# A change to a kernel

A Trainium2 kernel in raw Bass. Each change is traced through the code before it is run; then its result is given, and at the end why.

## The inputs

From the reference program:

~~~python
kernel_name = 'mk_lm_tower_d1_tok_ids1024_r4_8efcdd'
~~~

The reference program's inputs, by name, type and shape:

~~~text
x: int32 [1, 2048]
L0_tok_weight: float32 [32000, 256]
L0_attn_wq: float32 [256, 256]
L0_attn_wk: float32 [256, 256]
L0_attn_wv: float32 [256, 256]
L0_attn_out_w: float32 [256, 256]
L0_attn_out_b: float32 [256]
L0_ffn_Wr: float32 [256, 8]
L0_ffn_br: float32 [8]
L0_ffn_W_up: float32 [4, 256, 682]
L0_ffn_b_up: float32 [4, 682]
L0_ffn_W_down: float32 [8, 682, 256]
L0_ffn_b_down: float32 [8, 256]
~~~

## The kernel

This version passes the check below. Parts that the changes do not touch are left out, as marked.

~~~python
import concourse.bass as bass
from concourse import mybir
from contextlib import ExitStack
P = 128
S, D, H, DH = 2048, 256, 16, 16
VOCAB = 32000
E, F, GS = 8, 682, 2
NT = S // P
NC, CW = 4, 512
TC = NT // NC
K2 = D // P
EPS = 1e-5
PER_EXPERT = S // E
FT = -(-F // P)
FL = F - (FT - 1) * P
TW = 2000
TABLE_COLS = VOCAB * D // P
NCHUNK = TABLE_COLS // TW
RING = 8
AUX = 14
ALIBI = 12
KROWS = AUX + 6 * DH
Q_PART = [0, 0, 0, 1, 1, 2]
K_PART = [0, 1, 2, 0, 1, 0]
GH = 4
PAIRS = H // GH // 2
UNITS = 2 * sum(4 * c + 4 for c in range(NC))
STEPS = UNITS // 2
DIAGS = 2 * 4 * NC
SR, PR = 3, 5
SAFE = 30.0
ROUND_UP = 1.02
RING_CREDIT = RING
PV_CREDIT, EXP_CREDIT = 3, 3
LAG = 2
LEVELS = [28, 24, 20, 16, 12, 8, 4, 0]
def tower_kernel(nc, x, tok_weight, wq, wk, wv, out_w, out_b, Wr, br, W_up, b_up, W_down, b_down,
# ... lines 38 to 41 left out
    ALU = mybir.AluOpType
    ACT = mybir.ActivationFunctionType
    X = mybir.AxisListType.X
    ctx = ExitStack()
    with ctx:
        def sb(name, shape, dt):
            return ctx.enter_context(nc.sbuf_tensor(name, shape, dt))
        def sem(name):
            return ctx.enter_context(nc.semaphore(name))
        region_a = sb("region_a", [P, 16384], fp32)
        region_b = sb("region_b", [P, 12288], fp32)
        probs = sb("probs", [P, PR, 2 * CW], fp32)
        v_all = sb("v_all", [P, NT, H, DH + 1], fp32)
        v_grp = sb("v_grp", [P, 2, NT, GH, DH + 1], fp32)
        attn = sb("attn", [P, NT, D], fp32)
# ... lines 57 to 59 left out
        keep_sb = sb("keep_sb", [P, P], fp32)
# ... lines 61 to 65 left out
        o_sb = sb("o_sb", [P, CW], fp32)
# ... lines 67 to 101 left out
        rinv = small[:, 208:224]
# ... lines 103 to 116 left out
        ps = ctx.enter_context(nc.psum_tensor("ps", [P, 8, 512], fp32))
# ... lines 118 to 154 left out
        slow_in = sem("slow_in")
        slow_pos = sem("slow_pos")
        slow_scores = sem("slow_scores")
        slow_read = sem("slow_read")
        slow_trans = sem("slow_trans")
        slow_step = sem("slow_step")
        slow_shift = sem("slow_shift")
        opnd_in = [sem(f"opnd_in{b}") for b in range(2)]
        recip_step = sem("recip_step")
        pos_copied = sem("pos_copied")
        vg_ready = sem("vg_ready")
        score_done = sem("score_done")
        exp_done = sem("exp_done")
        masked = sem("masked")
        pv_done = sem("pv_done")
        o_copied = sem("o_copied")
        o_trans = sem("o_trans")
        o_normed = sem("o_normed")
# ... lines 173 to 244 left out
        eq_sum = sel[:, 1617:1618]
        sel_sum = sel[:, 1618:1619]
        zero_row = sel[:, 1620:1748]
        resid = sel[:, 1748:1876].rearrange("p (e t) -> p e t", e=E)
        token_sb = sel[:, 1880:1896].bitcast(bf16)
        y_sb = v_grp[:, :, :, :, :].rearrange("p a b c d -> p (a b c d)")[:, 0:1024].rearrange(
            "p (b m d) -> p b m d", b=2, m=2)
        lists = v_grp[:, :, :, :, :].rearrange("p a b c d -> p (a b c d)")[:, 1024:1200]
        list_f = lists[:, 0:80].rearrange("p (n v) -> p n v", n=2 * E)
        list_id = lists[:, 80:96].bitcast(u32)
        list_idf = lists[:, 96:112]
        list_g = lists[:, 112:128]
        block = ctx.enter_context(nc.Block())
        @block.sync
        def _(sp):
            with nc.allow_non_contiguous_dma(reason="a token per partition"):
                sp.dma_start(ids[:, :], x.rearrange("a (t p) -> p (a t)", p=P).bitcast(u32)).then_inc(load_ids, 16)
            sp.dma_start(ident[:, :], identity).then_inc(load_const, 16)
            sp.dma_start(keep_sb[:, :], keep).then_inc(load_const, 16)
            sp.dma_start(head_sb[:, :, :], head_rows).then_inc(load_const, 16)
            sp.dma_start(out_b_row, out_b.rearrange("(a n) -> a n", a=1)).then_inc(load_const, 16)
            sp.dma_start(wr_sb[:, :, :], Wr.rearrange("(k p) e -> p k e", p=P)).then_inc(load_const, 16)
            sp.dma_start(br_row, br.rearrange("(a n) -> a n", a=1)).then_inc(load_const, 16)
            for w, src in enumerate((wq, wk, wv, out_w)):
                sp.dma_start(w_raw[:, w, :, :], src.rearrange("(k p) n -> p k n", p=P)).then_inc(load_w, 16)
            table = tok_weight.rearrange("(p r) d -> p (r d)", p=P)
            with sp.Fori(0, NCHUNK // RING) as it:
                for s in range(RING):
                    sp.wait_ge(table_used, it * RING + s + 1 + RING_CREDIT - RING)
                    sp.dma_start(ring[:, s, :], table[:, bass.ds((it * RING + s) * TW, TW)]).then_inc(table_in[s], 16)
            sp.wait_ge(table_used, NCHUNK + RING_CREDIT)
            sp.dma_start(cos_sb, cos_t).then_inc(rope_in, 16)
# ... lines 277 to 282 left out
            with sp.If(sp.value_load(flag[0:1, 0:1]) != 0):
                sp.dma_start(key_sb, key_pos).then_inc(slow_pos, 16)
                sp.dma_start(q_pos, query_pos).then_inc(slow_pos, 16)
                with sp.Fori(0, PAIRS) as it:
                    for h in range(2 * GH):
                        sp.wait_ge(slow_scores, it * (2 * GH * NT) + h * NT)
                        head = it * (2 * GH) + h
                        sp.dma_start(slow_k[0:AUX, :], aux_k[bass.ds(head, 1), :, :].rearrange("a r n -> (a r) n")).then_inc(slow_in, 16)
                        sp.dma_start(slow_q[0:ALIBI, :], aux_q[bass.ds(head, 1), :, :].rearrange("a r n -> (a r) n")).then_inc(slow_in, 16)
                        sp.dma_start(slow_q[ALIBI:AUX, :], shift_lo[0:2, :]).then_inc(slow_in, 16)
                        for r in range(6):
                            at = AUX + r * DH
                            sp.dma_start(slow_k[at:at + DH, :], parts[h * DH:(h + 1) * DH, 1, K_PART[r], bass.ds(it, 1), :].rearrange("p a n -> p (a n)")).then_inc(slow_in, 16)
                            sp.dma_start(slow_q[at:at + DH, :], parts[h * DH:(h + 1) * DH, 0, Q_PART[r], bass.ds(it, 1), :].rearrange("p a n -> p (a n)")).then_inc(slow_in, 16)
                sp.wait_ge(slow_shift, 1)
                for a in range(2):
# ... lines 299 to 302 left out
            with sp.Fori(0, PAIRS) as it:
                for b in range(2):
                    sp.wait_ge(score_done, it * ((b + 1) * UNITS))
                    for j in range(GH):
                        head = it * (2 * GH) + (b * GH + j)
                        sp.dma_start(opnd[0:AUX, b, 0, j, :], aux_k[bass.ds(head, 1), :, :].rearrange("a r n -> (a r) n")).then_inc(opnd_in[b], 16)
                        sp.dma_start(opnd[0:ALIBI, b, 1, j, :], aux_q[bass.ds(head, 1), :, :].rearrange("a r n -> (a r) n")).then_inc(opnd_in[b], 16)
                        sp.dma_start(opnd[ALIBI:AUX, b, 1, j, :], shifts[:, bass.ds(head, 1), :].rearrange("r a n -> r (a n)")).then_inc(opnd_in[b], 16)
                        p0 = b * GH * DH + j * DH
                        for r in range(6):
                            at = AUX + r * DH
                            sp.dma_start(opnd[at:at + DH, b, 0, j, :], parts[p0:p0 + DH, 1, K_PART[r], bass.ds(it, 1), :].rearrange("p a n -> p (a n)")).then_inc(opnd_in[b], 16)
                            sp.dma_start(opnd[at:at + DH, b, 1, j, :], parts[p0:p0 + DH, 0, Q_PART[r], bass.ds(it, 1), :].rearrange("p a n -> p (a n)")).then_inc(opnd_in[b], 16)
            sp.wait_ge(score_done, (2 * PAIRS - 1) * UNITS)
            for g in range(E // GS):
                sp.dma_start(w_up_sb[:, g, :, :], W_up[g].rearrange("(k p) f -> p k f", p=P)).then_inc(w_up_in, 16)
                with nc.allow_non_contiguous_dma(reason="a bias per partition"):
                    sp.dma_start(b_up_sb[:, g, 0:FT - 1], b_up[g, 0:(FT - 1) * P].rearrange("(t p) -> p t", p=P)).then_inc(w_up_in, 16)
                    sp.dma_start(b_up_sb[0:FL, g, FT - 1:FT], b_up[g, (FT - 1) * P:F].rearrange("(p a) -> p a", a=1)).then_inc(w_up_in, 16)
            sp.wait_ge(opnd_in[0], 16 * 15 * GH * PAIRS)
            sp.wait_ge(opnd_in[1], 16 * 15 * GH * PAIRS)
            for e in range(E):
                sp.dma_start(w_down_sb[:, e, 0:FT - 1, :], W_down[e, 0:(FT - 1) * P, :].rearrange("(t p) d -> p t d", p=P)).then_inc(w_down_in, 16)
# ... lines 326 to 335 left out
            for t in range(NT):
                sp.wait_ge(x2_ready, t + 1)
                sp.dma_start(out_v[:, t, :], attn[:, t, :]).then_inc(h2_out, 16)
                sp.dma_start(x2_v[:, t, :], x2_sb[:, t, :]).then_inc(x2_out, 16)
            sp.wait_ge(h2_out, 16 * NT)
        def scatter(pool, e):
            if e == 0:
                pool.wait_ge(h2_out, 16 * NT)
            else:
                pool.wait_ge(y_out[(e - 1) % 2], 32 * ((e - 1) // 2 + 1))
            for m in range(2):
                pool.wait_ge(y_ready, 2 * e + m + 1)
                pool.indirect_dma_start(out.rearrange("a s d -> (a s) d"), bass.IndirectOffsetOnAxis(ap=list_id[:, 2 * e + m:2 * e + m + 1], axis=0), y_sb[:, e % 2, m, :], None, compute_op=ALU.add).then_inc(y_out[e % 2], 16)
        @block.gpsimd
        def _(pool):
            pool.memset(eps_col, EPS).then_inc(ones_set, 1)
            pool.memset(ones_col, 1.0).then_inc(ones_set, 1)
            pool.memset(ones_row, 1.0).then_inc(ones_set, 1)
            pool.memset(o_sb[:, 0:P], 1.0).then_inc(ones_set, 1)
            pool.wait_ge(load_ids, 16)
            for t in range(NT):
                pool.indirect_dma_start(attn[:, t, :], None, tok_weight, bass.IndirectOffsetOnAxis(ap=ids[:, t:t + 1], axis=0)).then_inc(rows_in, 16)
            pool.wait_ge(w_trans, 4)
            pool.memset(v_all[:, :, :, DH:DH + 1], 1.0).then_inc(v_ones, 1)
            for n in range(2 * NC):
                pool.wait_ge(roped_mul, 2 * n + 2)
                if n >= 2:
                    pool.wait_ge(part_dve, 2 * (n - 2) + 2)
                    pool.wait_ge(squared, n - 1)
                r = rope_f[:, 2 + n % 2, :, :]
                pool.tensor_tensor(out=r[:, 0, :], in0=rope_a[:, 0, :], in1=rope_a[:, 1, :], op=ALU.subtract).then_inc(roped, 1)
                pool.tensor_tensor(out=r[:, 1, :], in0=rope_b[:, 0, :], in1=rope_b[:, 1, :], op=ALU.add).then_inc(roped, 1)
            with pool.Fori(0, PAIRS) as it:
                for b in range(2):
                    if b == 0:
                        pool.wait_ge(v_copied, 2 * NC)
                    pool.wait_ge(pv_done, it * ((b + 1) * STEPS) + PV_CREDIT)
                    pool.tensor_copy(v_grp[:, b, :, :, :], v_all[:, :, bass.ds(it * (2 * GH) + b * GH, GH), :]).then_inc(vg_ready, 1)
            for e in range(E):
                pool.wait_ge(list_ready, e + 1)
                if e == 0:
                    pool.wait_ge(x2_out, 16 * NT)
                if e >= 2:
                    pool.wait_ge(tok_trans, e - 1)
                for m in range(2):
                    pool.indirect_dma_start(tok_rows[:, e % 2, m, :], None, x2_rows, bass.IndirectOffsetOnAxis(ap=list_id[:, 2 * e + m:2 * e + m + 1], axis=0)).then_inc(tok_in[e % 2], 16)
                if e >= 1:
                    scatter(pool, e - 1)
            scatter(pool, E - 1)
            for b in range(2):
                pool.wait_ge(y_out[b], 32 * (E // 2))
        @block.scalar
        def _(act):
            act.wait_ge(w_trans, 4)
            for w in range(4):
                act.activation(w_t[:, w, :, :], ps[:, w, :].rearrange("p (k n) -> p k n", k=K2), ACT.Copy, scale=0.25 if w == 0 else 1.0).then_inc(w_copied, 1)
            with act.Fori(0, NCHUNK // RING) as it:
                for s in range(RING):
                    act.wait_ge(table_in[s], it * 16 + 16)
                    act.activation(ring[:, s, :], ring[:, s, :], ACT.Abs, accum_out=abs_sum[:, bass.ds(it * RING + s, 1)]).then_inc(table_used, 1)
            act.wait_ge(ones_set, 4)
            act.wait_ge(var_ready, 1)
            act.activation(rstd, mv[:, :, 1], ACT.Sqrt, scale=c2, bias=eps_col).then_inc(std_ready, 1)
            act.wait_ge(xn_ready, 1)
            for n in range(NC):
                act.wait_ge(x_trans, n + 1)
                for k in range(K2):
# ... lines 403 to 406 left out
                for a in range(2):
                    t = n * TC + 2 * a
                    act.activation(v_all[:, t:t + 2, :, 0:DH], ps[:, 6 + a, :].rearrange("p (t h d) -> p t h d", t=2, h=H), ACT.Copy).then_inc(v_copied, 1)
                for o in range(2):
                    m = 2 * n + o
                    r = rope_f[:, 2 + m % 2, :, :]
                    e = rope_f[:, m % 2, :, :]
                    sl = slice(n * CW, (n + 1) * CW)
                    act.wait_ge(roped, 2 * m + 2)
                    act.activation(parts[:, o, 0, :, sl], r, ACT.Copy).then_inc(part_act, 1)
                    if m >= 1:
                        act.wait_ge(norm_done, m)
                    act.activation(squares, r, ACT.Square).then_inc(squared, 1)
                    act.wait_ge(part_dve, 2 * m + 1)
                    act.activation(parts[:, o, 1, :, sl], e, ACT.Copy).then_inc(part_act, 1)
            act.wait_ge(bound_in, 1)
            act.activation(norm2, norm2, ACT.Sqrt, scale=kmax[0:H, :]).then_inc(bound_ready, 1)
            with act.Fori(0, PAIRS) as it:
                for b in range(2):
                    u = 0
                    for c in range(NC):
                        for kt in range(4 * c + 4):
                            lo = max(0, kt - 4 * c) * P
                            for _ in range(2):
                                n = b * UNITS + u
                                act.wait_ge(score_done, it * (2 * UNITS) + n + 1)
                                act.wait_ge(pv_done, it * (2 * STEPS) + (n - PR) // 2 + 1 + PV_CREDIT)
                                act.activation(probs[:, n % PR, :].rearrange("p (j n) -> p j n", j=2)[:, :, lo:CW],
                                               ps[:, 2 * (u % SR):2 * (u % SR) + 2, lo:CW], ACT.Exp).then_inc(exp_done, 1)
                                u += 1
            for t in range(NT):
                act.wait_ge(at_trans, t + 1)
                if t >= 1:
                    act.wait_ge(y_done, t)
                act.activation(a_t[:, :, :], ps[:, 0, 0:256].rearrange("p (k n) -> p k n", k=K2), ACT.Copy).then_inc(at_copied, 1)
                act.wait_ge(var2_ready, t + 1)
                act.activation(rstd[:, t:t + 1], mv[:, t, 1:2], ACT.Sqrt, bias=eps_col).then_inc(std2_ready, 1)
                act.wait_ge(x2_trans, t + 1)
# ... lines 445 to 452 left out
            for e in range(E):
                for t in range(FT):
                    n = FL if t == FT - 1 else P
                    act.wait_ge(up_done, e * FT + t + 1)
                    if t == 0 and e >= 2:
                        act.wait_ge(down_done, 2 * (e - 1))
                    if e == 0 and t == 0:
                        act.wait_ge(mid_ones, 1)
                    act.activation(mid[0:n, e % 2, t, :], ps[0:n, 2 + t % 2, 0:256], ACT.Silu, bias=b_up_sb[0:n, e // GS, t:t + 1]).then_inc(mid_ready, 1)
        def expert_tok(dve, e):
            dve.wait_ge(tok_trans, e + 1)
            if e >= 2:
                dve.wait_ge(up_done, (e - 1) * FT)
            dve.tensor_copy(tok_t[:, e % 2, :, :], ps[:, 0, :].rearrange("p (k n) -> p k n", k=K2)).then_inc(tok_copied, 1)
        @block.vector
        def _(dve):
            steps = [0]
            def link(ins):
                steps[0] += 1
                ins.then_inc(dve_step, 1)
                dve.wait_ge(dve_step, steps[0])
            dve.memset(credits[:, 0:1], 0.0).then_inc(table_used, RING_CREDIT)
            dve.memset(credits[:, 1:2], 0.0).then_inc(pv_done, PV_CREDIT)
            dve.memset(credits[:, 2:3], 0.0).then_inc(exp_done, EXP_CREDIT)
            dve.wait_ge(table_used, NCHUNK + RING_CREDIT)
            dve.tensor_reduce(out=total, in_=abs_sum, op=ALU.add, axis=X).then_inc(sums_done, 1)
# ... lines 479 to 503 left out
            for n in range(NC):
                sl = slice(n * CW, (n + 1) * CW)
                for o in range(2):
# ... lines 507 to 511 left out
                    for buf, c_of, s_of in ((rope_a, q1, q2), (rope_b, q2, q1)):
                        dve.tensor_tensor(out=buf[:, 0, :], in0=c_of, in1=cos_sb[:, sl], op=ALU.mult)
                        dve.tensor_tensor(out=buf[:, 1, :], in0=s_of, in1=sin_sb[:, sl], op=ALU.mult).then_inc(roped_mul, 1)
                    r = rope_f[:, 2 + m % 2, :, :]
                    e = rope_f[:, m % 2, :, :]
# ... lines 517 to 521 left out
                    dve.wait_ge(norm_done, m + 1)
                    dst = norm2 if o == 0 else norm2k
                    dve.tensor_copy(dst[:, sl], ps[0:H, o, :]).then_inc(norm_copied, 1)
            dve.wait_ge(norm_copied, 2 * NC)
            link(dve.tensor_reduce(out=kmax[0:H, :], in_=norm2k, op=ALU.max, axis=X))
            dve.tensor_scalar(kmax[0:H, :], kmax[0:H, :], ROUND_UP * ROUND_UP, None, ALU.mult).then_inc(bound_in, 1)
            dve.wait_ge(bound_ready, 1)
            link(dve.tensor_scalar(shift_hi, norm2, -1.0, None, ALU.mult))
            dve.memset(shift_lo, 0.0).then_inc(shift_ready, 1)
            link(dve.tensor_reduce(out=within[0:H, :], in_=norm2, op=ALU.max, axis=X))
            dve.tensor_scalar(within[0:H, :], within[0:H, :], SAFE, None, ALU.is_le).then_inc(within_ready, 1)
            dve.wait_ge(within_sum, 1)
            dve.tensor_scalar(flag[:, :], ps[0:1, 7, 0:1], -1.0, float(H), ALU.mult, ALU.add).then_inc(flag_ready, 1)
            dve.wait_ge(flag_ready, 1)
            with dve.If(dve.value_load(flag[0:1, 0:1]) != 0):
                dve.wait_ge(slow_pos, 32)
                with dve.Fori(0, PAIRS) as it:
                    for h in range(2 * GH):
                        with dve.Fori(0, NT) as t:
                            n = it * (2 * GH * NT) + (t + h * NT)
                            dve.wait_ge(slow_scores, n + 1)
                            dve.wait_ge(slow_read, n * 4)
                            dve.tensor_scalar(slow_s, key_sb, q_pos, -1e30, ALU.is_gt, ALU.mult).then_inc(slow_read, 1)
                            dve.wait_ge(slow_read, n * 4 + 1)
                            dve.tensor_tensor(out=slow_s, in0=slow_s, in1=ps[:, 0:4, :].rearrange("p a n -> p (a n)"), op=ALU.add).then_inc(slow_read, 1)
                            dve.wait_ge(slow_read, n * 4 + 2)
                            dve.tensor_reduce(out=true_max[:, bass.ds(n, 1)], in_=slow_s, op=ALU.max, axis=X).then_inc(slow_read, 1)
                            dve.wait_ge(slow_read, n * 4 + 3)
                            dve.tensor_scalar(q_pos, q_pos, float(P), None, ALU.add).then_inc(slow_read, 1)
                        dve.wait_ge(slow_read, it * (2 * GH * NT * 4) + (h + 1) * NT * 4)
                        dve.tensor_scalar(q_pos, q_pos, -float(S), None, ALU.add).then_inc(slow_step, 1)
                        dve.wait_ge(slow_step, it * (2 * GH) + h + 1)
                dve.wait_ge(slow_trans, 1)
                mt = ps[:, 0, 0:2 * P].rearrange("p (a n) -> p a n", a=2)
                dve.tensor_scalar(max_rows, mt, -1.0, None, ALU.mult).then_inc(slow_step, 1)
                dve.wait_ge(slow_step, H + 1)
                dve.tensor_copy(max_hi, max_rows).then_inc(slow_step, 1)
                dve.wait_ge(slow_step, H + 2)
                dve.tensor_tensor(out=max_lo, in0=max_rows, in1=max_hi, op=ALU.subtract).then_inc(slow_shift, 1)
            with dve.Fori(0, PAIRS) as it:
                for b in range(2):
                    u = d = 0
                    for c in range(NC):
                        def finish(cc, bb, itv):
                            k = bb * NC + cc
                            dve.wait_ge(o_trans, itv * (2 * NC) + k + 1)
                            tr = ps[:, 7, :].rearrange("p (t j d) -> p t j d", t=4, j=GH)
                            dve.reciprocal(rinv.rearrange("p (t j) -> p t j", t=4), tr[:, :, :, DH]).then_inc(recip_step, 1)
                            dve.wait_ge(recip_step, itv * (2 * NC) + k + 1)
                            dst = attn[:, 4 * cc:4 * cc + 4, bass.ds(itv * (2 * GH * DH) + bb * GH * DH, GH * DH)].rearrange("p t (j d) -> p t j d", j=GH)
                            dve.tensor_tensor(out=dst, in0=tr[:, :, :, 0:DH], in1=rinv.rearrange("p (t j a) -> p t j a", t=4, a=1).to_broadcast([P, 4, GH, DH]), op=ALU.mult).then_inc(o_normed, 1)
                        for kt in range(4 * c + 4):
                            for _ in range(2):
                                n = b * UNITS + u
                                if kt >= 4 * c:
                                    lo = (kt - 4 * c) * P
                                    dve.wait_ge(exp_done, it * (2 * UNITS) + n + 1 + EXP_CREDIT)
                                    pv = probs[:, n % PR, :].rearrange("p (j n) -> p j n", j=2)[:, :, lo:lo + P]
                                    dve.tensor_tensor(out=pv, in0=pv, in1=keep_sb[:, :].rearrange("p (a n) -> p a n", a=1).to_broadcast([P, 2, P]), op=ALU.min).then_inc(masked, 1)
                                u += 1
                        k = b * NC + c
                        dve.wait_ge(pv_done, it * (2 * STEPS) + b * STEPS + u // 2 + PV_CREDIT)
                        dve.wait_ge(o_trans, it * (2 * NC) + k)
                        dve.tensor_copy(o_sb[:, :], ps[:, 6, :]).then_inc(o_copied, 1)
                        finish(c, b, it)
            for t in range(NT):
                dve.wait_ge(y_done, t + 1)
                dve.wait_ge(at_copied, t + 1)
                link(dve.scalar_tensor_tensor(out=attn[:, t, :], in0=tern[:, t, :], scalar=cval, in1=ps[:, 1, 0:256], op0=ALU.mult, op1=ALU.add))
                steps[0] += 1
                dve.bn_stats(out=stats[:, t, :], in_=attn[:, t, :]).then_inc(dve_step, 1)
                dve.wait_ge(dve_step, steps[0])
                dve.bn_aggr(out=mv[:, t, :], in_=stats[:, t, :]).then_inc(var2_ready, 1)
                dve.wait_ge(std2_ready, t + 1)
                link(dve.reciprocal(rinv[:, t:t + 1], rstd[:, t:t + 1]))
                link(dve.scalar_tensor_tensor(out=nbias[:, t:t + 1], in0=mv[:, t, 0:1], scalar=-1.0, in1=rinv[:, t:t + 1], op0=ALU.mult, op1=ALU.mult))
                dve.tensor_scalar(x2_sb[:, t, :], attn[:, t, :], rinv[:, t:t + 1], nbias[:, t:t + 1], ALU.mult, ALU.add).then_inc(x2_ready, 1)
                dve.wait_ge(logit_done, t + 1)
                dve.tensor_copy(logits[:, t, :], ps[:, 3, 0:E]).then_inc(logit_copied, 1)
            dve.wait_ge(logit_copied, NT)
            link(dve.tensor_reduce(out=lmax, in_=logits, op=ALU.max, axis=X))
            wide = lambda a: a.rearrange("p (t a) -> p t a", a=1).to_broadcast([P, NT, E])
            dve.tensor_tensor(out=logits, in0=logits, in1=wide(lmax), op=ALU.subtract).then_inc(logit_copied, 1)
            dve.wait_ge(expd, 1)
            link(dve.tensor_reduce(out=lsum, in_=logits, op=ALU.add, axis=X))
            link(dve.reciprocal(lsum, lsum))
            dve.tensor_tensor(out=soft.rearrange("p e t -> p t e"), in0=logits, in1=wide(lsum), op=ALU.mult).then_inc(soft_ready, 1)
            dve.wait_ge(soft_ready, 1)
            dve.tensor_copy(soft_rep.rearrange("p t (e s) -> p t e s", e=E), soft.rearrange("p e (t a) -> p t e a", a=1).to_broadcast([P, NT, E, P // E])).then_inc(soft_ready, 1)
            dve.wait_ge(sel_const, 16 * 5)
            link(dve.tensor_copy(values[:, :, :, 0:2], token_sb.rearrange("p (t a v) -> p t a v", t=NT, a=1).to_broadcast([P, NT, E, 2])))
            vv = values.rearrange("p t e v -> p e t v")
            link(dve.tensor_copy(vv[:, :, :, 2], soft))
# ... lines 615 to 647 left out
            dve.wait_ge(pos_copied, 1)
            def expert_out(e):
                for m in range(2):
                    dve.wait_ge(down_done, 2 * e + m + 1)
                    if e >= 2 and m == 0:
                        dve.wait_ge(y_out[e % 2], 32 * (e // 2))
                    dve.tensor_scalar(y_sb[:, e % 2, m, :], ps[:, 4 + m, 0:256], list_g[:, 2 * e + m:2 * e + m + 1], None, ALU.mult).then_inc(y_ready, 1)
            for e in range(E):
                for t in range(NT):
# ... lines 657 to 677 left out
        def _(pe):
# ... lines 679 to 686 left out
            pe.wait_ge(ones_set, 4)
            pe.matmul(ps[:, 7, 0:1], o_sb[:, 0:P], total, start=True, stop=True).then_inc(total_done, 1)
            pe.wait_ge(xn_ready, 1)
            pe.wait_ge(w_copied, 4)
            def norms(n):
                for o in range(2):
                    pe.wait_ge(squared, 2 * n + o + 1)
                    for k in range(K2):
                        last = pe.matmul(ps[0:H, o, :], head_sb[:, k, :], squares[:, k, :], start=(k == 0), stop=(k == K2 - 1))
                    last.then_inc(norm_done, 1)
            for n in range(NC):
                sl = slice(n * CW, (n + 1) * CW)
                if n >= 1:
# ... lines 700 to 715 left out
                    for k in range(K2):
                        last = pe.matmul(ps[:, 6 + t // 2, (t % 2) * D:(t % 2 + 1) * D], x_t[:, k, (n * TC + t) * P:(n * TC + t + 1) * P], w_t[:, 2, k, :], start=(k == 0), stop=(k == K2 - 1))
                last.then_inc(v_done, 1)
                norms(n)
            pe.wait_ge(norm_copied, 2 * NC)
            pe.wait_ge(v_copied, 2 * NC)
            pe.wait_ge(within_ready, 1)
            pe.matmul(ps[0:1, 7, 0:1], within[0:H, :], ones_col[0:H, :], start=True, stop=True).then_inc(within_sum, 1)
            pe.wait_ge(flag_ready, 1)
            with pe.If(pe.value_load(flag[0:1, 0:1]) != 0):
                with pe.Fori(0, PAIRS) as it:
                    for h in range(2 * GH):
                        pe.wait_ge(slow_in, it * (16 * 15 * 2 * GH) + 16 * 15 * (h + 1))
                        with pe.Fori(0, NT) as t:
                            pe.wait_ge(slow_read, it * (2 * GH * NT * 4) + (t * 4 + h * NT * 4))
                            for a in range(4):
                                last = pe.matmul(ps[:, a, :], slow_q[:, bass.ds(t * P, P)], slow_k[:, a * CW:(a + 1) * CW], start=True, stop=True)
                            last.then_inc(slow_scores, 1)
                pe.wait_ge(slow_read, H * NT * 4)
                for a in range(2):
                    last = pe.transpose(ps[:, 0, a * P:(a + 1) * P], true_max[:, a * P:(a + 1) * P], ident[:, :])
                last.then_inc(slow_trans, 1)
            with pe.Fori(0, PAIRS) as it:
                todo = []
                for b in range(2):
                    u = 0
                    for c in range(NC):
                        for kt in range(4 * c + 4):
                            todo.append((b, c, kt, u))
                            u += 2
                diag_count = [0]
                def scores(b, c, kt, u):
                    lo = max(0, kt - 4 * c) * P
                    if u == 0:
                        pe.wait_ge(opnd_in[b], it * (16 * 15 * GH) + 16 * 15 * GH)
                    for a in range(2):
                        n = b * UNITS + u + a
                        v = u + a
                        last_use = v - SR if v >= SR else -1 - (UNITS - 1 - v) % SR
                        pe.wait_ge(exp_done, it * (2 * UNITS) + b * UNITS + last_use + 1 + EXP_CREDIT)
                        for j in range(2):
                            last = pe.matmul(ps[:, 2 * ((u + a) % SR) + j, lo:CW],
                                             opnd[0:KROWS, b, 0, 2 * a + j, kt * P:(kt + 1) * P],
                                             opnd[0:KROWS, b, 1, 2 * a + j, c * CW + lo:(c + 1) * CW], start=True, stop=True)
                        last.then_inc(score_done, 1)
                def weigh(b, c, kt, u):
                    lo = max(0, kt - 4 * c) * P
                    n = b * UNITS + u
                    k = b * NC + c
                    if u == 0:
                        pe.wait_ge(vg_ready, it * 2 + b + 1)
                    if kt == 0:
                        pe.wait_ge(o_copied, it * (2 * NC) + k)
                    pe.wait_ge(exp_done, it * (2 * UNITS) + n + 2 + EXP_CREDIT)
                    if kt >= 4 * c:
                        diag_count[0] += 2
                        pe.wait_ge(masked, it * (2 * DIAGS) + diag_count[0])
                    for j in range(GH):
                        pv = probs[:, (n + j // 2) % PR, (j % 2) * CW + lo:(j % 2 + 1) * CW]
                        last = pe.matmul(ps[32 * j:32 * j + DH + 1, 6, lo:CW], v_grp[:, b, kt, j, :], pv,
                                         start=(kt == 0), stop=(kt == 4 * c + 3))
                    last.then_inc(pv_done, 1)
                def back(k):
                    pe.wait_ge(o_copied, it * (2 * NC) + k + 1)
                    pe.wait_ge(o_normed, it * (2 * NC) + k)
                    for t in range(4):
                        last = pe.transpose(ps[:, 7, t * P:(t + 1) * P], o_sb[:, t * P:(t + 1) * P], ident[:, :])
                    last.then_inc(o_trans, 1)
                backs = []
                for i in range(len(todo) + LAG):
                    if i < len(todo):
                        scores(*todo[i])
                    if backs:
                        back(backs.pop(0))
                    if i >= LAG:
                        b, c, kt, u = todo[i - LAG]
                        weigh(b, c, kt, u)
                        if kt == 4 * c + 3:
                            backs.append(b * NC + c)
                back(backs.pop(0))
            pe.wait_ge(exp_done, 2 * PAIRS * UNITS + EXP_CREDIT)
            pe.wait_ge(o_normed, 2 * PAIRS * NC)
            for t in range(NT):
                if t >= 1:
                    pe.wait_ge(at_copied, t)
                for k in range(K2):
                    last = pe.transpose(ps[:, 0, k * P:(k + 1) * P], attn[:, t, k * P:(k + 1) * P], ident[:, :])
                last.then_inc(at_trans, 1)
                pe.wait_ge(at_copied, t + 1)
# ... lines 805 to 824 left out
            pe.wait_ge(sel_const, 16 * 5)
            for r in range(len(LEVELS)):
                pe.wait_ge(counted, r + 1)
                pe.matmul(ps[:, 5, 0:1], same_sb, enough, start=True, stop=True).then_inc(digit_done, 1)
# ... lines 829 to 837 left out
            pe.wait_ge(w_down_in, 16 * 3 * E)
            def make_list(e):
                if e == 0:
                    pe.wait_ge(pos_copied, 1)
                if e >= 1:
                    pe.wait_ge(list_ready, e)
                for t in range(NT):
                    n = e * NT + t
                    pe.wait_ge(hot_ready, n + 1)
                    for m in range(2):
                        last = pe.matmul(ps[:, 6 + m, 16:21], hot[:, n % 8, m * P:(m + 1) * P], values[:, t, e, :], start=(t == 0), stop=(t == NT - 1))
                    last.then_inc(hot_used, 1)
            def expert(e):
                pe.wait_ge(tok_in[e % 2], 32 * (e // 2 + 1))
                if e >= 1:
# ... lines 853 to 879 left out
_INS = ['x', 'L0_tok_weight', 'L0_attn_wq', 'L0_attn_wk', 'L0_attn_wv', 'L0_attn_out_w', 'L0_attn_out_b',
        'L0_ffn_Wr', 'L0_ffn_br', 'L0_ffn_W_up', 'L0_ffn_b_up', 'L0_ffn_W_down', 'L0_ffn_b_down']
def constants():
    import numpy as np
    import ml_dtypes
    bf = ml_dtypes.bfloat16
    f32 = np.float32
    half = D // 2
    freqs = (f32(1.0) / np.power(f32(10000.0), np.arange(half, dtype=f32) / f32(half))).astype(f32)
    ang = (np.arange(S, dtype=f32)[None, :] * freqs[:, None]).astype(f32)
    pos = np.arange(S)
    slopes = np.array([2.0 ** (-8.0 * (i + 1) / H) for i in range(H)]).astype(f32)
    aux_k = np.zeros((H, AUX, S), f32)
    aux_q = np.zeros((H, ALIBI, S), f32)
    left = slopes.astype(np.float64)
    for part in range(3):
        s = left.astype(bf).astype(np.float64)
        left = left - s
        wide = np.repeat(s[:, None], S, 1)
        for n, place in enumerate((pos // P * P, pos % P)):
            row = 4 * part + 2 * n
            aux_k[:, row], aux_q[:, row] = place, wide
            aux_k[:, row + 1], aux_q[:, row + 1] = wide, -place
    aux_k[:, ALIBI:] = 1.0
    p, n = np.arange(P)[:, None], np.arange(P)[None, :]
    head_rows = np.zeros((P, K2, H), f32)
    for k in range(K2):
        head_rows[np.arange(P), k, k * (H // K2) + np.arange(P) // DH] = 1.0
    slots = P // E
    same = (p // slots == n // slots)
    slot_bits = np.stack([np.minimum(np.arange(P) % slots, (1 << (32 - s)) // 4 if s > 24 else slots) << s for s in LEVELS], 1)
    return {
        'cos_t': np.cos(ang.astype(np.float64)).astype(f32),
        'sin_t': np.sin(ang.astype(np.float64)).astype(f32),
        'aux_k': aux_k.astype(bf),
        'aux_q': aux_q.astype(bf),
        'identity': np.eye(P, dtype=f32),
        'identity_h': np.eye(P, dtype=f32).astype(bf),
        'keep': np.where(p <= n, f32(3e38), f32(0)).astype(f32),
        'head_rows': head_rows.astype(bf),
        'same_expert': same.astype(f32),
        'later_slices': (same & (p < n)).astype(f32),
        'slot_bits': slot_bits.astype(np.int32),
        'counting': np.broadcast_to(np.arange(PER_EXPERT, dtype=f32), (P, PER_EXPERT)).astype(bf),
        'token_parts': np.stack([np.broadcast_to(np.arange(NT), (P, NT)), np.broadcast_to(np.arange(P)[:, None], (P, NT))], -1).reshape(P, 2 * NT).astype(bf),
        'key_pos': np.broadcast_to(np.arange(S, dtype=f32), (P, S)).copy(),
        'query_pos': np.arange(P, dtype=f32)[:, None].copy(),
    }
def build(nc, arrays, mybir_):
    args = [nc.dram_tensor(f"in_{n}_dram", a.shape, mybir_.dt.from_np(a.dtype), kind="ExternalInput").ap()
            for n, a in arrays.items()]
    out = nc.dram_tensor("out_0_dram", (1, S, D), mybir_.dt.float32, kind="ExternalOutput").ap()
    shifts = nc.dram_tensor("shifts_dram", (2, H, S), mybir_.dt.bfloat16, kind="Internal").ap()
    x2_rows = nc.dram_tensor("x2_rows_dram", (S, D), mybir_.dt.float32, kind="Internal").ap()
    tower_kernel(nc, *args, out, shifts, x2_rows)
def kernel(**inputs):
    import numpy as _np
    import concourse.bacc as _bacc
    from concourse import mybir as _mybir
    from concourse.bass_utils import run_bass_kernel_spmd as _run
    nc = _bacc.Bacc("TRN2", target_bir_lowering=False, num_devices=1)
    arrays = {n: _np.ascontiguousarray(inputs[n]) for n in _INS}
    arrays.update(constants())
    build(nc, arrays, _mybir)
    r = _run(nc, [{f"in_{n}_dram": a for n, a in arrays.items()}], core_ids=[0])
    return r.results[0]["out_0_dram"]
~~~

## The check

Each version is built for the chip and then run in the instruction-level simulator with its race detector on. The run must end, and the outputs must be finite and agree with the reference within bounds. A version can fail by a data race, a semaphore race, a deadlock, NaN or inf, wrong values, a read of memory that it has not written, or a refusal by the build. The simulator fills memory that was never written with NaN and refuses most reads of bytes that still belong to an earlier tile. The race detector takes semaphore waits and drains, with what follows from them, as order. Queue order serves between TensorE's matmuls and transposes, except in the row-tile case below; on another engine it does not order a compute instruction's write after an earlier compute instruction's read, whatever the distance. It also counts as data races, when nothing orders them, two engines on one PSUM bank and 32-partition quadrant, reads included; two matmuls from different row tiles of one tiling mode into one bank and quadrant; and two Pool instructions in which different Q7 cores both read or both write the same 16 partitions, the cores being counted from each operand's start partition. A wait on an engine's compute instruction covers its earlier compute instructions. Most reads of SBUF or PSUM bytes last written under another tensor's name are refused, padding included.

## Change 1, to the kernel above

~~~diff
--- before.py
+++ after.py
@@ -423,13 +423,17 @@
             act.activation(norm2, norm2, ACT.Sqrt, scale=kmax[0:H, :]).then_inc(bound_ready, 1)
             with act.Fori(0, PAIRS) as it:
                 for b in range(2):
-                    u = 0
+                    u = diag = 0
                     for c in range(NC):
                         for kt in range(4 * c + 4):
                             lo = max(0, kt - 4 * c) * P
                             for _ in range(2):
                                 n = b * UNITS + u
-                                act.wait_ge(score_done, it * (2 * UNITS) + n + 1)
+                                if kt < 4 * c:
+                                    act.wait_ge(score_done, it * (2 * UNITS) + n + 1)
+                                else:
+                                    diag += 1
+                                    act.wait_ge(masked, it * (2 * DIAGS) + b * DIAGS + diag)
                                 act.wait_ge(pv_done, it * (2 * STEPS) + (n - PR) // 2 + 1 + PV_CREDIT)
                                 act.activation(probs[:, n % PR, :].rearrange("p (j n) -> p j n", j=2)[:, :, lo:CW],
                                                ps[:, 2 * (u % SR):2 * (u % SR) + 2, lo:CW], ACT.Exp).then_inc(exp_done, 1)
@@ -540,6 +544,7 @@
                         with dve.Fori(0, NT) as t:
                             n = it * (2 * GH * NT) + (t + h * NT)
                             dve.wait_ge(slow_scores, n + 1)
+                            dve.wait_ge(slow_step, it * (2 * GH) + h)
                             dve.wait_ge(slow_read, n * 4)
                             dve.tensor_scalar(slow_s, key_sb, q_pos, -1e30, ALU.is_gt, ALU.mult).then_inc(slow_read, 1)
                             dve.wait_ge(slow_read, n * 4 + 1)
@@ -548,9 +553,8 @@
                             dve.tensor_reduce(out=true_max[:, bass.ds(n, 1)], in_=slow_s, op=ALU.max, axis=X).then_inc(slow_read, 1)
                             dve.wait_ge(slow_read, n * 4 + 3)
                             dve.tensor_scalar(q_pos, q_pos, float(P), None, ALU.add).then_inc(slow_read, 1)
-                        dve.wait_ge(slow_read, it * (2 * GH * NT * 4) + (h + 1) * NT * 4)
                         dve.tensor_scalar(q_pos, q_pos, -float(S), None, ALU.add).then_inc(slow_step, 1)
-                        dve.wait_ge(slow_step, it * (2 * GH) + h + 1)
+                dve.wait_ge(slow_step, H)
                 dve.wait_ge(slow_trans, 1)
                 mt = ps[:, 0, 0:2 * P].rearrange("p (a n) -> p a n", a=2)
                 dve.tensor_scalar(max_rows, mt, -1.0, None, ALU.mult).then_inc(slow_step, 1)
@@ -575,8 +579,8 @@
                                 n = b * UNITS + u
                                 if kt >= 4 * c:
                                     lo = (kt - 4 * c) * P
-                                    dve.wait_ge(exp_done, it * (2 * UNITS) + n + 1 + EXP_CREDIT)
-                                    pv = probs[:, n % PR, :].rearrange("p (j n) -> p j n", j=2)[:, :, lo:lo + P]
+                                    dve.wait_ge(score_done, it * (2 * UNITS) + n + 1)
+                                    pv = ps[:, 2 * (u % SR):2 * (u % SR) + 2, lo:lo + P]
                                     dve.tensor_tensor(out=pv, in0=pv, in1=keep_sb[:, :].rearrange("p (a n) -> p a n", a=1).to_broadcast([P, 2, P]), op=ALU.min).then_inc(masked, 1)
                                 u += 1
                         k = b * NC + c
@@ -725,8 +729,8 @@
             with pe.If(pe.value_load(flag[0:1, 0:1]) != 0):
                 with pe.Fori(0, PAIRS) as it:
                     for h in range(2 * GH):
-                        pe.wait_ge(slow_in, it * (16 * 15 * 2 * GH) + 16 * 15 * (h + 1))
                         with pe.Fori(0, NT) as t:
+                            pe.wait_ge(slow_in, it * (16 * 15 * 2 * GH) + 16 * 15 * (h + 1))
                             pe.wait_ge(slow_read, it * (2 * GH * NT * 4) + (t * 4 + h * NT * 4))
                             for a in range(4):
                                 last = pe.matmul(ps[:, a, :], slow_q[:, bass.ds(t * P, P)], slow_k[:, a * CW:(a + 1) * CW], start=True, stop=True)
@@ -743,7 +747,6 @@
                         for kt in range(4 * c + 4):
                             todo.append((b, c, kt, u))
                             u += 2
-                diag_count = [0]
                 def scores(b, c, kt, u):
                     lo = max(0, kt - 4 * c) * P
                     if u == 0:
@@ -767,9 +770,6 @@
                     if kt == 0:
                         pe.wait_ge(o_copied, it * (2 * NC) + k)
                     pe.wait_ge(exp_done, it * (2 * UNITS) + n + 2 + EXP_CREDIT)
-                    if kt >= 4 * c:
-                        diag_count[0] += 2
-                        pe.wait_ge(masked, it * (2 * DIAGS) + diag_count[0])
                     for j in range(GH):
                         pv = probs[:, (n + j // 2) % PR, (j % 2) * CW + lo:(j % 2 + 1) * CW]
                         last = pe.matmul(ps[32 * j:32 * j + DH + 1, 6, lo:CW], v_grp[:, b, kt, j, :], pv,
@@ -915,7 +915,7 @@
         'aux_q': aux_q.astype(bf),
         'identity': np.eye(P, dtype=f32),
         'identity_h': np.eye(P, dtype=f32).astype(bf),
-        'keep': np.where(p <= n, f32(3e38), f32(0)).astype(f32),
+        'keep': np.where(p <= n, f32(3e38), f32(-1e9)).astype(f32),
         'head_rows': head_rows.astype(bf),
         'same_expert': same.astype(f32),
         'later_slices': (same & (p < n)).astype(f32),
~~~

### Trace

1. The diff, hunk by hunk.
 - ACT exp loop: a counter `diag` is added. For kt >= 4c the `score_done` wait becomes a `masked` wait. It touches `probs` and PSUM banks 0-5.
 - DVE slow branch: a `slow_step` wait enters the inner loop.
 - DVE slow branch, after the inner loop: the `slow_read` wait before the `-S` step and the `slow_step` wait after it go. `slow_step >= H` follows the loops.
 - DVE mask: it waits on `score_done` instead of `exp_done`, and its operand moves from `probs` to `ps`, banks 2*(u%3) and the next.
 - PE slow branch: the `slow_in` wait moves into the t loop.
 - PE `diag_count` goes.
 - PE `weigh` loses its `masked` wait.
 - `keep` holds -1e9 in place of 0 below the diagonal.

2. Values: is masking before the exponential equivalent? Keys are on partitions and queries on the free axis. `min(score, 3e38)` leaves a score, and `min(score, -1e9)` gives -1e9, whose Exp is 0. Before, `min(exp, 0)` gave 0. The same result comes out, and the column sum from the ones column is unchanged. The values agree.

3. Operand legality of the mask. `out=pv, in0=pv` is fp32 in PSUM with shape [P, 2, P] over two banks. `in1` is `keep_sb` in SBUF, so only one tensor input is from PSUM, and the Trainium skill (PSUM page) allows VectorE 4-byte writes there. The start partitions are 0 for both. Legal.

4. Bank sharing. Unit u lives in banks 2*(u%3), 2*(u%3)+1. PE writes them and increments `score_done`; DVE waits `score_done >= it*160+n+1`, writes, and increments `masked`; ACT waits `masked`, reads, and increments `exp_done`. PE returns to the pair only after the exp of unit v-3. For a diagonal unit the chain is PE, DVE, ACT, PE. For other units DVE does not touch the pair. No two engines meet on one bank here.

5. Counts of `masked`. UNITS = 2*(4+8+12+16) = 80, STEPS = 40, DIAGS = 32. Each chunk gives 4 kt times 2 = 8 masks, four chunks give 32 per b, and 64 per trip. ACT's first wait is 1, the last of b=0 is 32, the first of b=1 is 33, and the last is 64, which equals 2*DIAGS. The counts fit. The removed wait in `weigh` is implied: it waits `exp_done` for unit n+1, and that exp comes after its mask, with no later write to `probs` by DVE.

6. Does the new dependence of ACT on DVE close a cycle? DVE's program order per chunk is: masks of the chunk, then `pv_done >= it*80 + b*40 + u//2 + 3`, then the `o_sb` copy, then `finish`, which waits `o_trans`. Only afterwards do the next chunk's masks come. PE's order at step i is scores(i), a pending back, weigh(i-2).
 First trips, it=0, b=0, c=0: scores(0) writes units 0 and 1, with waits on `exp_done` of 2 and 3, met by the credit of 3 (last_use -2 gives 80*0-2+1+3 = 2; last_use -1 gives 3). scores(1) has v=2 with last_use -3, wait 1, and v=3 with last_use 0, wait 4, meaning the exp of unit 0. That exp needs masked >= 1, and DVE's first mask needs only score_done >= 1. It runs.

7. Transition c=0 to c=1. Chunk 0 is i=0..3; weigh(3) is at i=5, and back(0) at i=6 after scores(6). scores(4) to scores(6) wait at most for the exp of unit 10. Units 0-7 are masked by DVE before it turns to `pv_done`, and units 8-15 are chunk 1 with kt 0..3, not diagonal, so ACT needs no DVE. weigh(3) is reached, DVE copies, back(0) issues, `finish` ends, and DVE reaches the mask of unit 16 (i=8). Chunks 2 and 3 begin with 8 and 12 plain kt, so they have more room. These transitions close.

8. Transition b=0, c=3 to b=1, c=0. Here the next chunk begins with a diagonal kt at once. todo[39] is (0,3,15,78), todo[40] is (1,0,0,0), todo[41] is (1,0,1,2).
 i=40: scores(40) writes v=0 and 1. last_use for v=0 is -1-(79%3) = -2, wait 80-2+1+3 = 82, the exp of unit 78. For v=1 it is -1, wait 83, the exp of unit 79. Units 78 and 79 carry masks 31 and 32, which DVE issues within chunk 3 before its `pv_done` wait. Both are met. Then weigh(38) makes pv_done 39+3 = 42.
 i=41: scores(41), a=0, v=2: last_use -1-(77%3) = -3, wait 81, met. a=1, v=3: last_use = 0, wait `exp_done >= 80+0+1+3 = 84`. That needs the exp of unit n=80.

9. Can unit 80's exp run? ACT has b=1, c=0, kt=0, diag=1: `masked >= 0+32+1 = 33`. The 33rd mask is DVE's first instruction of b=1. Before it DVE must pass, for b=0 c=3, `pv_done >= 0+0+80//2+3 = 43`, then the `o_sb` copy and `finish(3)`. The value 43 comes from weigh(39), issued by PE at i=41 after scores(41). PE stands in scores(41) at `exp_done >= 84`; pv_done is 42.
 The ring is PE waits ACT (84), ACT waits DVE (33), DVE waits PE (43). None of the three credits covers it: `EXP_CREDIT` and `PV_CREDIT` are already in the numbers. No other printed line increments `masked`. Before the change ACT's wait was `score_done >= 81`, which scores(40) meets, so the ring was open there. It is independent of data and schedule.

10. Slow branch. The new `slow_step >= it*8+h` orders `q_pos` after the previous -S. However, the `-S` step reads and writes `q_pos` after the +P step of t=15 with the `slow_read` wait gone. The Vector page of the Trainium skill says same-engine read-after-write is not safe without a wait. That is a data race if the branch is taken. It is taken only if `flag` is nonzero, that is, some head's norm bound exceeds SAFE = 30; the drawn inputs are not printed, and the shift path exists as an exception. The PE move of `slow_in` repeats a satisfied threshold for t > 0 and loses nothing.

11. Weighing. The cycle of step 9 is met on the first trip of the main attention loop on every schedule. The `q_pos` race would come earlier, but only on inputs that take the slow branch, which ordinary inputs should not. The forecast is a hang at the change from b=0 to b=1.

Verdict before the run: it deadlocks (chance of passing: 3 in 100).

### Result

The version deadlocked.

~~~text
DeadlockException: Deadlock detected!
simulate(): machine quiescent with 25 timeline(s) still parked — deadlock:
  Core 0: DVE waits for PE, PE waits for ACT, ACT waits for DVE.
  The program has branches, so an instruction said to be still to come may never run.
  Core 0: DVE is stuck at I-3700 (EventSemaphore, just before kernel.py:589): pv_done (Sem159) is 42 and must be >= 43. PE I-5177 (Matmult, kernel.py:775) adds 1 on each pass of its loop, and PE is stuck in that loop at I-5784; 79 more instructions would add to it.
  Core 0: PE is stuck at I-5784 (Matmult, kernel.py:760): exp_done (Sem157) is 83 and must be >= 84. ACT I-1745 (Activation, kernel.py:438) adds 1 on each pass of its loop, and ACT is stuck in that loop at I-2226; 159 more instructions would add to it.
  Core 0: ACT is stuck at I-2226 (EventSemaphore, just 
~~~

## Trying a fix

Step 9 found it: `pv_done` 42 against 43 holds DVE, `exp_done` 83 against 84 holds PE; ACT's cut line is its `masked` 33. Units 80 to 82 need masks before `finish(3)`; hoisting only those of the b boundary suffices. Step 10's `q_pos` race needs its `slow_read` wait.

~~~diff
--- before.py
+++ after.py
@@ -554,4 +554,5 @@
                             dve.wait_ge(slow_read, n * 4 + 3)
                             dve.tensor_scalar(q_pos, q_pos, float(P), None, ALU.add).then_inc(slow_read, 1)
+                        dve.wait_ge(slow_read, it * (2 * GH * NT * 4) + (h + 1) * NT * 4)
                         dve.tensor_scalar(q_pos, q_pos, -float(S), None, ALU.add).then_inc(slow_step, 1)
                 dve.wait_ge(slow_step, H)
@@ -566,4 +567,8 @@
                 for b in range(2):
                     u = d = 0
+                    def mask(n, v, lo):
+                        dve.wait_ge(score_done, it * (2 * UNITS) + n + 1)
+                        pv = ps[:, 2 * (v % SR):2 * (v % SR) + 2, lo:lo + P]
+                        dve.tensor_tensor(out=pv, in0=pv, in1=keep_sb[:, :].rearrange("p (a n) -> p a n", a=1).to_broadcast([P, 2, P]), op=ALU.min).then_inc(masked, 1)
                     for c in range(NC):
                         def finish(cc, bb, itv):
@@ -578,10 +583,10 @@
                             for _ in range(2):
                                 n = b * UNITS + u
-                                if kt >= 4 * c:
-                                    lo = (kt - 4 * c) * P
-                                    dve.wait_ge(score_done, it * (2 * UNITS) + n + 1)
-                                    pv = ps[:, 2 * (u % SR):2 * (u % SR) + 2, lo:lo + P]
-                                    dve.tensor_tensor(out=pv, in0=pv, in1=keep_sb[:, :].rearrange("p (a n) -> p a n", a=1).to_broadcast([P, 2, P]), op=ALU.min).then_inc(masked, 1)
+                                if kt >= 4 * c and (b == 0 or u >= 4):
+                                    mask(n, u, (kt - 4 * c) * P)
                                 u += 1
+                        if b == 0 and c == NC - 1:
+                            for v in range(4):
+                                mask(UNITS + v, v, v // 2 * P)
                         k = b * NC + c
                         dve.wait_ge(pv_done, it * (2 * STEPS) + b * STEPS + u // 2 + PV_CREDIT)
~~~

Masks 33 to 36 need only scores(40) and scores(41). The exp of unit 80 frees scores(41), weigh(39) raises `pv_done` to 43, and unit 82's exp lets scores(42) reach back(3). Units 84 to 87 are masked after `finish(3)`. Mask order and the total of 64 per trip stay. The trip boundary already drains through the last back. The remaining risk is a race in the new PSUM masking that the deadlock hid. Chance of passing: 88 in 100.

The patched version passed the check.

The run confirms that unit 80's exponential no longer waits behind `pv_done` 43; the patched version was not run on a chip. It cures the ring, keeping masking before the exponential. It gives up little: the last b=0 copy now follows masks 33 to 36, though only 33 must precede that `pv_done` wait. The restored `slow_read` wait takes back one line of the change, and no run tested it alone.

## Why change 1 failed

Each engine runs its waits in program order, and in the printed code no increment from outside the ring is still to come on its three semaphores. Before the change, ACT waited on `score_done` >= 81, which scores(40) meets, so the exponential of unit 80 did not need mask 33. The semaphore arithmetic is the program's own, so a chip would hang too (not run).

The trace in hindsight. The forecast was right, and by the real cause. Steps 8 and 9 decided it, and both hold. Step 10's second fault, the `-float(S)` update of `q_pos` with no wait on the preceding `float(P)` update, is mended in the patched version. Step 11's view that ordinary inputs skip the slow branch is a guess, since the inputs are not printed. The results settle the ring.

To carry over. When a step that followed an engine's work is moved before it, so that the engine now waits for it, run all queues by hand over every section boundary where the next section reaches that step at once or within the lookahead of the engine that feeds it. Look for a wait in the queue of the engine that does the step that needs work queued, on any engine, behind a wait for the helped engine's result.
